# A change to a kernel

A Trainium2 kernel in raw Bass. Each change is traced through the code before it is run; then its result is given, and at the end why.

## The inputs

From the reference program:

~~~python
kernel_name = 'mk_cond_seq_d2_seqx_r4_29cc88'
~~~

The reference program's inputs, by name, type and shape:

~~~text
x: float32 [2, 1024, 288]
cond_1152: float32 [2, 288]
L0_cond_P: float32 [288, 64]
L0_cond_W: float32 [2016, 288]
L0_cond_b: float32 [2016]
L1_cond_qkv_w: float32 [288, 864]
L1_cond_qkv_b: float32 [864]
L1_cond_proj_w: float32 [288, 288]
L1_cond_proj_b: float32 [288]
L1_cond_fc1_w: float32 [288, 1152]
L1_cond_fc1_b: float32 [1152]
L1_cond_fc2_w: float32 [1152, 288]
L1_cond_fc2_b: float32 [288]
L1_cond_ada_w: float32 [288, 1728]
L1_cond_ada_b: float32 [1728]
~~~

## The kernel

This version passes the check below. Parts that the changes do not touch are left out, as marked.

~~~python
from contextlib import ExitStack
import concourse.bass as bass
from concourse import mybir
F32 = mybir.dt.float32
F16 = mybir.dt.float16
ALU = mybir.AluOpType
ACT = mybir.ActivationFunctionType
AX = mybir.AxisListType
B, T, D = 2, 1024, 288
R = 64
H, DH = 16, 18
MLP = 4 * D
P = 128
# ... lines 14 to 17 left out
BLK = ((0, 128), (128, 128), (256, 32))
# ... lines 19 to 25 left out
def build(nc, x, c, pmat, wskew, bskew, qkv_w, qkv_b, proj_w, proj_b, fc1_w, fc1_b, fc2_w, fc2_b, ada_w, ada_b, out):
    with ExitStack() as ctx:
        def sb(name, shape, dt=F32):
            return ctx.enter_context(nc.sbuf_tensor(name, shape, dt))
        def sem(name):
            return ctx.enter_context(nc.semaphore(name))
        psum = ctx.enter_context(nc.psum_tensor("psum", [P, 8, 512], F32))
        bank = [psum[:, i, :] for i in range(8)]
# ... lines 34 to 62 left out
        MOD = sb("MOD", [P, 4, 3, B])
        ident = sb("ident", [P, P])
# ... lines 65 to 69 left out
        def part(rows, *dims):
            n = 1
            for d in dims:
                n *= d
            a = scratch[0:rows, used[0]:used[0] + n]
            used[0] += n
            if len(dims) == 2:
                a = a.rearrange("p (a b) -> p a b", a=dims[0])
            if len(dims) == 3:
                a = a.rearrange("p (a b c) -> p a b c", a=dims[0], b=dims[1])
            return a
        VR = part(WROWS, 2, B, WTILES)
        BR = part(WROWS, WTILES)
        ADAB = part(1, 6 * D)
        below = part(P, R + 2)
        lowrow = sb("lowrow", [P, 1])
        primed = sb("primed", [P, 1])
        TWO = part(R, R)
        II = part(P, P)
        PS = part(P, 3, R)
        PT2 = part(P, D)
        CT = part(P, 3, B)
        SC = part(P, 3, 3, B)
        GA = part(P, 2 * R + 2)
        RI = part(P, R + 2)
# ... lines 95 to 101 stand in the diff
        UP = part(R, B, R)
        NEGI = part(P, R)
        XX = part(P, 2 * R)
        YY = part(P, 2, 2 * R)
        T1 = part(P, R)
        NTs = part(P, R)
        o = 4 * 2112
        assert used[0] <= o
        GATEB = scratch[0:1, o:o + 2 * D].rearrange("p (g n) -> p g n", g=2)
        SC32 = scratch[:, o + 2 * D:o + 2 * D + 96].rearrange("p (b n) -> p b n", b=3)
        ST = sb("ST", [P, 2, 8, NT])
        MV = sb("MV", [P, 2, NT, 2])
        BN = sb("BN", [P, 2, 6])
        MX = sb("MX", [P, NCH, 64])
        MRT = sb("MRT", [64, NCH, P], F16)
        RD = sb("RD", [P, 2, 2, 16])
# ... lines 118 to 130 left out
        HQ = stage[:, 0:4096].bitcast(F16).rearrange("p (a w h e c) -> p a w h e c", a=2, w=2, h=H, e=2)
# ... lines 132 to 142 left out
        vd = nc.dram_tensor("skew_entries", [B, NSKEW], F32, kind="Internal").ap()
        values_d = nc.dram_tensor("value_rows", [2 * NCH, 8, 2, 16, D], F32, kind="Internal").ap()
        in_p, in_c, in_w, in_br, in_ada, in_adab = (sem(n) for n in ("in_p", "in_c", "in_w", "in_br", "in_ada", "in_adab"))
        in_b2, x_bias = sem("in_b2"), sem("x_bias")
        in_wq, in_wp, in_w1, in_w2 = (sem(n) for n in ("in_wq", "in_wp", "in_w1", "in_w2"))
        in_x = [sem(f"in_x{i}") for i in range(NCH)]
        consts = sem("consts")
        dense = sem("dense")
        pool_step = sem("pool_step")
        ct_clear = sem("ct_clear")
        silu_e = sem("silu_e")
# ... lines 154 to 160 stand in the diff
        a_row, a_sign, two_ready = sem("a_row"), sem("a_sign"), sem("two_ready")
        fill_ready, fill_done = sem("fill_ready"), sem("fill_done")
        skew_psum, skew_ready = sem("skew_psum"), sem("skew_ready")
        exp_psum, exp_sb = sem("exp_psum"), sem("exp_sb")
        diag, root, basis = sem("diag"), sem("root"), sem("basis")
        rot_psum, rot_sb, z_split = sem("rot_psum"), sem("rot_sb"), sem("z_split")
        delta_ready, x_rot = sem("delta_ready"), sem("x_rot")
        weights = sem("weights")
        folded = sem("folded")
        mod_part = sem("mod_part")
        bn_s, stats, root2, scales = sem("bn_s"), sem("stats"), sem("root2"), sem("scales")
# ... lines 172 to 184 left out
        s_ready, exp_done = sem("s_ready"), sem("exp_done")
        pv_ready, o_sum, o_norm = (sem(n) for n in ("pv_ready", "o_sum", "o_norm"))
        proj_ready, proj_mul, x_mid = sem("proj_ready"), sem("proj_mul"), sem("x_mid")
        fc1_ready, gelu_sb, g_high, g_low = sem("fc1_ready"), sem("gelu_sb"), sem("g_high"), sem("g_low")
        fc2_ready, y_mul, y_ready = sem("fc2_ready"), sem("y_mul"), sem("y_ready")
        y_out = [sem(f"y_out{i}") for i in range(6)]
        xn_main = sem("xn_main")
        vg_clear, ot_ready, o_turned = sem("vg_clear"), sem("ot_ready"), sem("o_turned")
        PIV = [bank[0], bank[1]]
        SPREAD = [bank[2], bank[5]]
# ... lines 195 to 201 stand in the diff
        work = ["P'", (0, 0), (0, 1), (0, 2), (2, 0), (2, 1), (2, 2), (1, 0), (1, 1), (1, 2), (3, 0), (3, 1), (3, 2),
                "ada 0", "ada 1", (0, 3), (1, 3), "mod"]
        A_STEP = {"P'": 3, "ada 0": 1, "mod": 2, "ada 1": 1}
        ZT_AT = 34
        ADA_ROWS = ((0, 1, 3, 4), (2, 5))
        FG = len(work) - 1
        NFILL = FG + 5
        XDONE = [work.index((i + 2, 2)) + 1 for i in range(2)]
        pieces = []
        for n, w in enumerate(work):
            pieces += [(n, p_) for p_ in range({"P'": 6, "mod": 3}.get(w, 4 if w[0] == "a" else 6 if w[1] == 3 else 4))]
        last_piece = {n: i for i, (n, _) in enumerate(pieces)}
        ROWS_AT = 4
        PRELUDE, KEEP, SHORT, THIN = 2, 320, 192, 96
        LAG = 2
        EXP_AT = 44
        piece_at, k, short, thin = [], 7, set(range(ROWS_AT, ROWS_AT + 3)), set()
        for n, w in enumerate(work):
# ... lines 220 to 241 left out
        TRB = [bank[0], bank[1]]
        TR3 = [bank[0], bank[1], bank[4]]
        TR0 = [bank[0], bank[1], bank[7]]
        QB = [bank[7], bank[5], bank[6]]
        MXB, OB, PO = [bank[3], bank[4]], [bank[2], bank[7]], [bank[5], bank[6]]
        SB = [[bank[0], bank[1]], MXB]
        FB = [bank[2], bank[3], bank[4]]
        YB = [bank[5], bank[6]]
# ... lines 250 to 252 left out
        UB, CB = [bank[2], bank[5]], [bank[6], bank[7]]
# ... lines 254 to 261 left out
        for pr in range(2 * NCH - 1):
            for k, at in enumerate((6, 6, 7, 8, 9, 9, 10, 11)):
                slots.setdefault(6 * pr + at, []).append(len(jobs))
# ... lines 265 to 270 left out
        JOB = {j: i for i, j in enumerate(jobs)}
# ... lines 272 to 289 left out
        def operand(s_, c_, w, g, rows):
            b, u = divmod(s_, 16)
            pr, v = divmod(4 * u + g, 16)
            at = 16 * P * pr + P * v
            return QKT[b][R * c_:R * c_ + rows, w, at:at + P]
# ... lines 295 to 299 left out
        def _(sp):
            for b, (r0, n) in enumerate(BLK):
                sp.dma_start(PS[0:n, b, :], pmat[r0:r0 + n, :]).then_inc(in_p, 16)
            sp.wait_ge(ct_clear, 1)
            for b, (r0, n) in enumerate(BLK):
                sp.dma_start(CT[0:n, b, :], c[:, r0:r0 + n].rearrange("b p -> p b"), allow_slow_non_contiguous=True).then_inc(in_c, 16)
# ... lines 306 to 310 left out
            def staged(w, bias, dst, s_):
# ... lines 312 to 314 left out
                for g in range(2):
                    sp.dma_start(dst[96 + g:97 + g, 2, :], bias.rearrange("(a n) -> a n", a=1)).then_inc(s_, 16)
# ... lines 317 to 319 left out
            for b, (r0, n) in enumerate(BLK):
                sp.dma_start(ADA[0:n, b, :], ada_w[r0:r0 + n, :]).then_inc(in_ada, 16)
# ... lines 322 to 328 left out
            for i in range(0, R - 1, 2):
                at, rows = i * (2 * R - 1 - i) // 2, min(2, R - 1 - i)
                src = bass.AP(tensor=vd.tensor, offset=vd.offset + at, ap=[[R - 2 - i, rows], [NSKEW, B], [1, R - 1 - i]])
                sp.dma_start(UP[i:i + rows, :, i + 1:R], src, allow_slow_non_contiguous=True).then_inc(up_in, 16)
# ... lines 333 to 350 left out
            def max_row(n):
# ... lines 352 to 355 left out
                for c_ in range(2):
                    at = 32 * P * (n % 2)
                    row = QKT[n // 2][R * c_ + MROWS:R * c_ + MROWS + 1, 0, at:at + 32 * P]
# ... lines 359 to 372 left out
            for t in range(NT):
                sp.wait_ge(y_ready, t + 1)
                sp.dma_start(out[t // 8].rearrange("(p a) d -> p a d", a=8)[:, t % 8, :], YT[:, t % 6, :]).then_inc(y_out[t % 6], 16)
            for j in range(6):
                sp.wait_ge(y_out[j], 16 * len(range(j, NT, 6)))
        @block.gpsimd
        def _(pool):
            steps = [0]
            def chain(ins):
                steps[0] += 1
                ins.then_inc(pool_step, 1)
                pool.wait_ge(pool_step, steps[0])
            pool.memset(CT[:, :, :], 0.0).then_inc(ct_clear, 1)
            chain(pool.memset(ident[:, :], 0.0))
            chain(pool.memset(below[:, :], -1.0))
            chain(pool.memset(GA[LOWER, :], 0.0))
            chain(pool.affine_select(out=ident[:, :], in_=ident[:, :], compare_op=ALU.not_equal, fill=1.0, base=0,
                                     pattern=[[-1, P]], channel_multiplier=1))
            for g in range(2):
                half = below[R * g:R * g + R, :]
                chain(pool.affine_select(out=half, in_=half, compare_op=ALU.is_gt, fill=0.0, base=LAG * g,
                                         pattern=[[-1, R + 2]], channel_multiplier=1))
            chain(pool.memset(SC32[:, :, :], 0.0))
            chain(pool.memset(ones[:, :], 1.0))
            chain(pool.tensor_scalar(TWO, ident[0:R, 0:R], 2.0, None, ALU.mult))
            pool.tensor_copy(GA[UPPER, R:2 * R], ident[0:R, 0:R]).then_inc(consts, 1)
            pool.wait_ge(consts, 1)
            for g in range(2):
                at = slice(R * g, R * g + R)
                chain(pool.tensor_scalar(NEGI[at, :], ident[at, at], -1.0, None, ALU.mult))
            pool.memset(UP[:, :, :], 0.0).then_inc(up_clear, 1)
            for g in range(2):
                for h in range(2):
                    chain(pool.tensor_copy(II[R * g:R * g + R, R * h:R * h + R], ident[R * g:R * g + R, R * g:R * g + R]))
            chain(pool.tensor_copy(order.rearrange("p (v m) -> p v m", v=16), ident.rearrange("p (m v) -> p v m", m=8)))
            chain(pool.tensor_copy(ident16[:, :], ident[:, :]))
            pool.memset(MOD[:, :, :, :], 0.0).then_inc(consts, 1)
            pool.wait_ge(consts, 2)
            chain(pool.memset(lowrow[:, :], 0.0))
            chain(pool.memset(lowrow[64:P, :], -1.0))
            chain(pool.affine_select(out=lowrow[96:P, :], in_=lowrow[96:P, :], compare_op=ALU.not_equal, fill=0.0, base=0,
                                     pattern=[[0, 1]], channel_multiplier=1))
            for src, dst, n, s_ in ((SWQ, WQ, 3 * D, in_wq), (SW1, W1, MLP, in_w1)):
                pool.wait_ge(s_, 96)
                chain(pool.tensor_scalar(src[:, 0:2, :], src[:, 0:2, :], FINE, None, ALU.mult))
                chain(pool.tensor_copy(dst[:, 0:2, :], src[:, 0:2, :]))
                pool.tensor_tensor(dst[:, 2:4, :], src[:, 0:2, :], dst[:, 0:2, :], ALU.subtract).then_inc(weights, 1)
                r = slice(0, 98)
                chain(pool.tensor_scalar(src[r, 2, :], src[r, 2, :], FINE, None, ALU.mult))
                chain(pool.tensor_copy(dst[r, 4, :], src[r, 2, :]))
                chain(pool.tensor_scalar(dst[r, 4, :], dst[r, 4, :], lowrow[r, :], None, ALU.mult))
                pool.tensor_tensor(dst[r, 4, :], src[r, 2, :], dst[r, 4, :], ALU.add).then_inc(weights, 1)
            pool.wait_ge(in_w2, 16)
            chain(pool.tensor_scalar(SW2, SW2, FINE, None, ALU.mult))
            chain(pool.tensor_copy(W2[:, 0], SW2))
            pool.tensor_tensor(W2[:, 1], SW2, W2[:, 0], ALU.subtract).then_inc(weights, 1)
            chain(pool.tensor_copy(TOK, ident[:, 0:8]))
            for j in range(1, 16):
                chain(pool.tensor_tensor(TOK, TOK, ident[:, 8 * j:8 * j + 8], ALU.add))
            for i in range(TPC):
                a_, e = divmod(i, 2)
                hot = TOK.unsqueeze(1).broadcast_to([P, H, 8])
                chain(pool.tensor_scalar(HQ[:, a_, 0, :, e, HALVES:MROWS], hot, MASK[0], None, ALU.mult))
                chain(pool.tensor_scalar(HQ[:, a_, 1, :, e, HALVES:MROWS], hot, -MASK[1], MASK[1], ALU.mult, ALU.add))
                chain(pool.memset(HQ[:, a_, 0, :, e, MROWS:R], 0.0))
                pool.memset(HQ[:, a_, 1, :, e, MROWS:R], MROW).then_inc(att_const, 1)
                pool.wait_ge(att_const, i + 1)
            for i in range(2):
                cols = slice(CH * i, CH * i + CH)
                pool.wait_ge(fill_done, work.index((i, 3)) + 1)
                chain(pool.tensor_copy(ZS[:, 0, cols], ZT[:, cols]))
                pool.tensor_tensor(ZS[:, 1, cols], ZT[:, cols], ZS[:, 0, cols], ALU.subtract).then_inc(z_split, 1)
# ... lines 445 to 456 left out
            for b in range(B):
                r = slice(0, 98)
                chain(pool.tensor_tensor(WPG[:, 0:2, :], SWP[:, 0:2, :], GATE0[:, b, :].unsqueeze(1).broadcast_to([P, 2, D]), ALU.mult))
                chain(pool.tensor_copy(WP[:, b, 0:2, :], WPG[:, 0:2, :]))
                pool.tensor_tensor(WP[:, b, 2:4, :], WPG[:, 0:2, :], WP[:, b, 0:2, :], ALU.subtract).then_inc(folded, 1)
                chain(pool.tensor_tensor(WPG[r, 2, :], SWP[r, 2, :], GATE0[r, b, :], ALU.mult))
                chain(pool.tensor_copy(WP[r, b, 4, :], WPG[r, 2, :]))
                chain(pool.tensor_scalar(WP[r, b, 4, :], WP[r, b, 4, :], lowrow[r, :], None, ALU.mult))
                pool.tensor_tensor(WP[r, b, 4, :], WPG[r, 2, :], WP[r, b, 4, :], ALU.add).then_inc(folded, 1)
# ... lines 466 to 473 left out
            for b in range(B):
                chain(pool.tensor_scalar(GB2[:, b, :], GATE[:, b, :], FINE * FINE, None, ALU.mult))
                chain(pool.tensor_tensor(GB2[:, b, :], GB2[:, b, :], B2ALL, ALU.mult))
            for t in range(NT):
                pool.wait_ge(proj_mul, t + 1)
                pool.tensor_tensor(X[:, t, :], X[:, t, :], YT[:, t % 6, :], ALU.add).then_inc(x_mid, 1)
            for t in range(NT):
                pool.wait_ge(xn_main, TPC * (NCH + t // TPC) + t % TPC + 1)
                pool.wait_ge(g_low, NF * min(t // TPC + 1, TPC - 1) + 2 * (t % TPC) + 1)
                pool.tensor_tensor(X[:, t, :], X[:, t, :], GB2[:, t // 8, :], ALU.add).then_inc(x_bias, 1)
        @block.tensor
        def _(pe):
            def clock(out, left, cols):
                pe.matmul(out[:, 0:cols], left, left[:, 0:1].broadcast_to([P, cols]), start=True, stop=True)
            pe.wait_ge(dense, 1)
            for _ in range(PRELUDE):
                clock(FILL[1], XX[:, :], CH)
            pe.wait_ge(in_p, 48)
# ... lines 492 to 503 stand in the diff
                    h, b = divmod(p_, 3)
                    r0, k = BLK[b]
                    mm = pe.matmul(f[R * h:R * h + R, r0:r0 + k], PS[0:k, b, :], ident[0:k, 0:k], start=True, stop=True)
                elif work[n] == "mod":
                    if p_ == 0:
                        pe.wait_ge(fill_done, work.index("ada 0") + 1)
                    r0, k = BLK[p_]
                    mm = pe.transpose(f[0:k, P * p_:P * p_ + P], AD[:, 0, r0:r0 + k], ident[:, :])
                elif work[n][0] == "a":
                    if p_ == 0:
# ... lines 514 to 516 left out
                    for j, v in enumerate(ADA_ROWS[int(work[n][-1])]):
                        o_, cols = f[32 * j:32 * j + 32, 0:D], slice(D * v, D * v + D)
                        if p_ < 3:
                            k = BLK[p_][1]
                            mm = pe.matmul(o_, SC32[0:k, p_, :], ADA[0:k, p_, cols], start=(p_ == 0), stop=False)
                        else:
                            bias = GATEB[:, j, :] if work[n] == "ada 1" else ADAB[:, cols]
                            mm = pe.matmul(o_, ones[0:1, 0:32], bias, start=False, stop=True)
                elif work[n][1] < 3:
                    i, b = work[n]
                    if b == 0 and p_ == 0:
                        pe.wait_ge(in_x[i], 16)
                    r0, k = BLK[b]
                    mm = pe.transpose(f[0:k, P * p_:P * p_ + P], X[:, TPC * i + p_, r0:r0 + k], ident[:, :])
                else:
                    i = work[n][0]
                    if p_ == 0:
                        pe.wait_ge(fill_done, XDONE[i])
                    q, b = divmod(p_, 3)
                    r0, k = BLK[b]
                    for h in range(2):
                        c0 = CH * (i + 2 * h) + 2 * P * q
                        mm = pe.matmul(f[R * h:R * h + R, 2 * P * q:2 * P * (q + 1)], PS[0:k, b, :],
                                       XT[0:k, b, c0:c0 + 2 * P], start=(b == 0), stop=(b == 2))
                if pieces[last_piece[n]] == (n, p_):
                    mm.then_inc(fill_ready, 1)
            def gate(n):
                f = MISC
                pe.wait_ge(fill_done, n)
                g, b = divmod(n - FG - 1, 2)
                row = 32 * g + b
                pe.matmul(f[:, 0:D], ident[0:R, row:row + 1].broadcast_to([R, P]), AD[0:R, 1, :], start=True, stop=True).then_inc(fill_ready, 1)
            def skew_matrix():
                pe.wait_ge(consts, 2)
                pe.wait_ge(up_in, 16 * (R // 2))
                pe.matmul(IIP, ident[:, :], II[:, :], start=True, stop=True)
                for b in range(B):
                    o_ = EXPM[R * b:R * b + R, 0:R]
                    pe.matmul(o_, ident[0:R, 0:R], UP[:, b, :], start=True, stop=False)
                    mm = pe.matmul(o_, UP[:, b, :], NEGI[UPPER, :], start=False, stop=True)
                mm.then_inc(skew_psum, 1)
            def exp_step(n):
                if n == 0:
                    pe.wait_ge(skew_ready, 2)
                pe.wait_ge(exp_sb, n + 1)
                src = YY[:, n % 2, :]
                for h in range(2):
                    cols = slice(R * h, R * h + R)
                    for b in range(B):
                        g = slice(R * b, R * b + R)
                        lhs = (XX if n < 3 else src)[g, R - R * h:2 * R - R * h]
                        mm = pe.matmul(EXPM[g, cols], lhs, src[g, cols], start=True, stop=True)
                mm.then_inc(exp_psum, 1)
            for k in range(LAST):
                j = k - LAG
                out = PIV[k % 2][LOWER, 0:R + 1]
                if 2 <= k <= R:
                    pe.wait_ge(row_ready, k - 1)
                if 0 <= j < R - 1:
                    pe.matmul(out, ident[LOWER, R + j:R + j + 1].broadcast_to([R, R]), ROWS[LOWER, j % 4, :], start=True, stop=False)
                if k < R:
                    pe.wait_ge(new, k + 2)
# ... lines 579 to 588 stand in the diff
                if k < R:
                    out = EXPM if k < EXP_AT else SPREAD[1]
                    if k in short or k in thin:
                        clock(out[0:32, :], ident[:, 0:32], SHORT if k in short else THIN)
                    else:
                        clock(out, ident[:, :], KEEP)
                if 0 <= k - EXP_AT - 2 < NEXP:
                    exp_step(k - EXP_AT - 2)
                for i, (n, p_) in enumerate(pieces):
                    if piece_at[i] == k:
                        filler(n, p_)
                if k == ROWS_AT:
                    pe.wait_ge(silu, 1)
                for i in range(2 * (k - ROWS_AT), 2 * (k - ROWS_AT) + 2):
                    if 0 <= i < 6:
                        b, kb = divmod(i, 3)
                        r0, n = BLK[kb]
                        mm = pe.matmul(SPREAD[b][:, r0:r0 + n], SC32[0:n, kb, b:b + 1].broadcast_to([n, P]), ident[0:n, 0:n],
                                       start=True, stop=True)
                        if i == 5:
                            pe.wait_ge(in_br, 16)
                            mm = pe.matmul(BRP, ident[0:WROWS, 0:WROWS], BR, start=True, stop=True)
# ... lines 611 to 614 left out
            def kept(t):
                if t == 1:
                    pe.wait_ge(fill_done, FG + 1)
                pe.matmul(XB[t][:, 0:D], ident[:, :], X[:, t, :], start=True, stop=False)
# ... lines 619 to 622 left out
            last = YY[:, NEXP % 2, :]
            for b in range(B):
                g = slice(R * b, R * b + R)
                mm = pe.matmul(EXPM[g, 0:R], last[g, R:2 * R], V2[g, :], start=True, stop=True)
            mm.then_inc(rot_psum, 1)
            pe.wait_ge(a_sign, R)
            kept(2)
            pe.wait_ge(rot_sb, 1)
            for b in range(B):
                g = slice(R * b, R * b + R)
                mm = pe.matmul(ROTP[g, 0:R], T1[g, :], V2[g, :], start=True, stop=True)
            mm.then_inc(rot_psum, 1)
            clock(PIV[1], ident[:, :], 2 * P)
            pe.wait_ge(rot_sb, 2)
            for b in range(B):
                g = slice(R * b, R * b + R)
                mm = pe.matmul(PIV[0][g, 0:D], NTs[g, :], PT2[g, :], start=True, stop=True)
            mm.then_inc(rot_psum, 1)
            clock(PIV[1], ident[:, :], 2 * P)
            pe.wait_ge(rot_sb, 3)
            pe.wait_ge(z_split, 2)
            def delta(t, parts=slice(0, 3)):
# ... lines 645 to 649 left out
                g = slice(R * b, R * b + R)
                out = XB[t] if t < TPC else FILL[t % 2]
# ... lines 652 to 657 left out
            def turn(n, blocks=(0, 1, 2)):
# ... lines 659 to 661 left out
                for b in blocks:
                    r0, k = BLK[b]
# ... lines 664 to 669 left out
                    for j in range(TPC):
                        cols = slice(P * j, P * j + P)
                        rows = 96 if b == 2 else P
# ... lines 673 to 676 left out
                        if n < NCH:
                            mm = pe.transpose(f[0:rows, cols], XN[:, n % 2, j, r0:r0 + rows], order[:, :])
                            continue
                        if not attended:
                            mm = pe.transpose(f[0:rows, cols], XN[:, n % 2, j, r0:r0 + rows], ident[:, :])
                            continue
                        at = D * (TPC * (n - NCH) + j) + r0
                        if b < 2:
                            mm = pe.transpose(f[:, cols], stage[:, at:at + P], ident[:, :])
                        else:
                            for g in range(3):
                                mm = pe.matmul(f[32 * g:32 * g + 32, cols], stage[:, at:at + 32], ident[:, :], start=True, stop=True)
# ... lines 689 to 704 left out
            def max_turn(out, n):
                pe.wait_ge(mx_used, 8 * (n + 1))
                return pe.transpose(out[0:64, 0:P], MX[:, n, :], ident[:, :])
# ... lines 708 to 730 left out
            def qkv(gu):
# ... lines 732 to 741 left out
                for p_, (a_, w_, r) in enumerate(PARTS):
                    if gu % NQ == 0 and p_ == 6:
                        pe.wait_ge(split_done, 3 * n + 3)
                    mm = pe.matmul(UB[gu % 2][:, 0:D], HT[0:r, n % 2, a_, P * a:P * a + P], WQ[0:r, w_, D * w:D * w + D],
                                   start=(p_ == 0), stop=(p_ == 6))
                mm.then_inc(qk_ready, 1)
            for t, parts in ((0, slice(0, 2)), (1, slice(0, 2)), (0, slice(2, 3)), (1, slice(2, 3)), (2, slice(0, 3)), (3, slice(0, 3))):
                delta(t, parts)
            for _ in range(3):
                clock(PIV[1], ident[:, :], 2 * P)
            for t in range(TPC, TPC + 2):
                delta(t)
                clock(PIV[1], ident[:, :], 2 * P)
# ... lines 755 to 796 left out
            def turn_values(w):
# ... lines 798 to 801 left out
                for c_ in range(2):
                    pe.wait_ge(ot_ready, 2 * w + c_ + 1)
                    for q in range(4):
                        mm = pe.transpose(OB[c_][:, P * q:P * q + P], OT[c_][:, P * q:P * q + P], ident[:, :])
# ... lines 806 to 826 left out
            def project(n):
# ... lines 828 to 830 left out
                for j in range(TPC):
# ... lines 832 to 834 left out
                    for p_, (a_, w_, r) in enumerate(PARTS):
                        if j == 0 and p_ == 6:
                            pe.wait_ge(split_done, 3 * n + 3)
                        mm = pe.matmul(QB[t % 3][:, 0:D], HT[0:r, n % 2, a_, P * j:P * j + P], WP[0:r, t // 8, w_, :], start=(p_ == 0), stop=(p_ == 6))
# ... lines 839 to 843 left out
            def fc1(n):
# ... lines 845 to 847 left out
                for m in range(NF):
# ... lines 849 to 855 left out
                    for p_, (a_, w_, r) in enumerate(PARTS):
                        if m == 0 and p_ == 6:
                            pe.wait_ge(split_done, 3 * n + 3)
                        mm = pe.matmul(FB[idx % 3], W1[0:r, w_, P * m:P * m + P], HT[0:r, n % 2, a_, :], start=(p_ == 0), stop=(p_ == 6))
                    mm.then_inc(fc1_ready, 1)
            def fc2(n, j):
# ... lines 862 to 868 left out
                cols = slice(P * j, P * j + P)
# ... lines 870 to 880 left out
        def _(act):
            act.wait_ge(in_c, 48)
            act.activation(SC[:, 0], CT[:, :, :], ACT.Exp, scale=-1.0).then_inc(silu_e, 1)
            def fill_out(n):
                act.wait_ge(fill_ready, n + 1)
                f = FILL[n % 2] if n <= FG else MISC
# ... lines 887 to 893 left out
                elif work[n] == "mod":
                    act.wait_ge(consts, 2)
                    fv = f[:, 0:3 * P].rearrange("p (m v b) -> p v m b", m=3, v=4)[:, :, :, 0:B]
                    for q in range(2):
                        cp = act.activation(MOD[:, q:4:2, 0:2, :], fv[:, q:4:2, 0:2, :], ACT.Copy, scale=FINE, bias=FINE * q)
                        for rep in range(3):
                            cp = act.activation(MOD[32 * rep:32 * rep + 32, q:4:2, 2, :], fv[0:32, q:4:2, 2, :], ACT.Copy, scale=FINE, bias=FINE * q)
                            if rep < 2 or q == 0:
                                cp.then_inc(mod_part, 1)
                elif work[n][0] == "a":
                    g = int(work[n][-1])
                    rows = 32 * len(ADA_ROWS[g])
                    cp = act.copy(AD[0:rows, g, :], f[0:rows, 0:D])
                else:
                    i, b = work[n]
                    if b < 3:
                        k = BLK[b][1]
                        cp = act.copy(XT[0:k, b, CH * i:CH * i + CH], f[0:k, :])
                    else:
                        act.wait_ge(v_all, 1)
# ... lines 914 to 925 stand in the diff
                if k == EXP_AT:
                    act.wait_ge(skew_psum, 1)
                    for h in range(2):
                        act.mul(XX[:, R * h:R * h + R], EXPM[:, 0:R], (1 - 2 * h) * 2.0 ** -SQUARINGS).then_inc(skew_ready, 1)
            act.wait_ge(diag, 1)
            act.activation(dg[:, 2:3], dg[:, 0:1], ACT.Sqrt, scale=1.0).then_inc(root, 1)
            act.wait_ge(root, 4)
            act.mul(V2[LOWER, :], GA[UPPER, R:2 * R], dg[:, 5:6]).then_inc(basis, 1)
            def norm_root(q):
                l, t0, k = NORMS[q]
                act.wait_ge(stats, q + 1)
                act.activation(ST[:, l, 1, t0:t0 + k], ST[:, l, 0, t0:t0 + k], ACT.Sqrt).then_inc(root2, 1)
            def turn_out(n, l, blocks=(0, 1, 2)):
# ... lines 939 to 946 left out
                for b in blocks:
                    idx = 3 * n + b
                    act.wait_ge(tr_ready, idx + 1)
                    rows = 96 if b == 2 else P
                    batch = (n % NCH) // 2
                    src, high = (TR3[b] if l is None else TR0[b] if n == 0 else TRB[idx % 2])[0:rows, :], HT[0:rows, n % 2, 4 if b == 2 else b, :]
# ... lines 953 to 957 left out
                    full = T32[0:rows, idx % 2, :]
                    for dst, s_ in ((full, t32_ready), (high, cast_done)):
                        act.activation(dst, src, ACT.Identity, scale=MOD[0:rows, 2 * l + 1, b, batch:batch + 1],
                                       bias=MOD[0:rows, 2 * l, b, batch:batch + 1]).then_inc(s_, 1)
            def high(gu):
# ... lines 963 to 977 left out
                act.mul(dst[:, :, 0:2, :] if w else dst[:, :, 0:3:2, :], src.unsqueeze(2).broadcast_to([P, H, 2, DH]),
# ... lines 979 to 1015 left out
            def exponentials(s_):
# ... lines 1017 to 1019 left out
                act.activation(E[:, s_ % 2, :, :], psum[:, 3:5, :] if s_ > PAIRED and s_ % 2 else psum[:, 0:2, :], ACT.Exp, scale=DH ** -0.5 / (QSCALE * QSCALE)).then_inc(exp_done, 1)
# ... lines 1021 to 1041 left out
            act.activation(primed[:, :], ones[:, 0:1], ACT.Sqrt)
# ... lines 1043 to 1053 left out
            def gelu(n):
                for m in range(NF):
# ... lines 1056 to 1063 left out
                    act.activation(G32[:, idx % 2, :], FB[idx % 3], ACT.Gelu, scale=1.0 / (FINE * FINE)).then_inc(gelu_sb, 1)
# ... lines 1065 to 1067 left out
        def _(dve):
            dve.memset(XX[:, :], 1.0).then_inc(dense, 1)
            dve.wait_ge(consts, 1)
            dve.wait_ge(in_p, 48)
            dve.tensor_copy(GA[LOWER, LAG:R + LAG], PS[0:R, 0, :]).then_inc(new, 1)
            dve.wait_ge(gram, 1)
            dve.tensor_copy(GA[UPPER, 0:R], EXPM[0:R, 0:R]).then_inc(new, 1)
            def silu_cond():
                dve.wait_ge(silu_e, 1)
                dve.tensor_scalar(SC[:, 1], SC[:, 0], 1.0, None, ALU.add).then_inc(silu_e, 1)
                dve.wait_ge(silu_e, 2)
                dve.reciprocal(SC[:, 2], SC[:, 1]).then_inc(silu_e, 1)
                dve.wait_ge(silu_e, 3)
                dve.tensor_tensor(SC32[:, :, 0:B], SC[:, 2], CT[:, :, :], ALU.mult).then_inc(silu, 1)
            def skew_entries(k):
                for n in skew_now(k):
                    if n == 0:
                        dve.wait_ge(in_w, 16)
                        dve.wait_ge(row_psum, 2)
                    if n >= 4:
                        dve.wait_ge(v_sum, n - 3)
# ... lines 1089 to 1097 stand in the diff
                    dve.wait_ge(skew_ready, 2)
                    op = dve.scalar_tensor_tensor(out=dst, in0=XX[:, :], scalar=0.25, in1=IIP, op0=ALU.mult, op1=ALU.add)
                else:
                    dve.wait_ge(exp_psum, n + 1)
                    if n < 2:
                        op = dve.scalar_tensor_tensor(out=dst, in0=EXPM[:, 0:2 * R], scalar=1.0 / (3 - n), in1=II[:, :], op0=ALU.mult, op1=ALU.add)
                    elif n == 2:
                        op = dve.tensor_copy(dst, EXPM[:, 0:2 * R])
                    else:
                        dve.wait_ge(exp_sb, n + 1)
                        op = dve.scalar_tensor_tensor(out=dst, in0=YY[:, n % 2, :], scalar=2.0, in1=EXPM[:, 0:2 * R], op0=ALU.mult, op1=ALU.add)
# ... lines 1109 to 1115 stand in the diff
                    at = slice(R if k == R else 0, P if k >= LAG else R)
                    if k < R:
                        dve.wait_ge(piv_row, k + 1)
                    if k >= LAG:
# ... lines 1120 to 1133 stand in the diff
                if k == V_END:
                    dve.wait_ge(v_sum, B * WTILES)
                    dve.tensor_tensor(VR[:, 1], VR[:, 0], BRP.unsqueeze(1).broadcast_to([WROWS, B, WTILES]), ALU.add).then_inc(v_all, 1)
                if -1 <= k - EXP_AT - 2 < NEXP:
                    exp_out(k - EXP_AT - 2)
                if k == R - 1:
                    dve.wait_ge(piv_inv, R)
                    dve.tensor_tensor_reduce(DJ, RI[UPPER, 0:R], ident[0:R, 0:R], 0.25, 0.0, ALU.mult, ALU.add, dg[:, 0:1]).then_inc(diag, 1)
            dve.wait_ge(root, 1)
            dve.reciprocal(dg[:, 3:4], dg[:, 2:3]).then_inc(root, 1)
            dve.wait_ge(a_sign, R)
            dve.tensor_reduce(dg[:, 1:2], SG[LOWER, :], AX.X, ALU.add).then_inc(diag, 1)
            dve.wait_ge(root, 2)
# ... lines 1147 to 1153 stand in the diff
            dve.wait_ge(rot_psum, 1)
            dve.tensor_copy(T1[:, :], EXPM[:, 0:R]).then_inc(rot_sb, 1)
            dve.wait_ge(rot_psum, 2)
            dve.tensor_copy(NTs[:, :], ROTP[:, 0:R]).then_inc(rot_sb, 1)
            dve.wait_ge(rot_psum, 3)
            dve.tensor_scalar(ROT[:, 0, :], PIV[0][:, 0:D], RANGE, None, ALU.mult).then_inc(rot_sb, 1)
            dve.wait_ge(rot_sb, 3)
            dve.scalar_tensor_tensor(out=ROT[:, 1, :], in0=PIV[0][:, 0:D], scalar=RANGE, in1=ROT[:, 0, :],
                                     op0=ALU.mult, op1=ALU.subtract).then_inc(rot_sb, 1)
            def stat(l, t):
# ... lines 1164 to 1169 left out
            def norm_var(q):
                l, t0, k = NORMS[q]
                dve.wait_ge(bn_s, 2 * (NT * l + t0 + k))
                dve.tensor_scalar(ST[:, l, 0, t0:t0 + k], MV[:, l, t0:t0 + k, 1], EPS, None, ALU.add).then_inc(stats, 1)
            def norm_scales(q):
# ... lines 1175 to 1180 left out
                dve.tensor_tensor(s_[:, 3, :], s_[:, 2, :], s_[:, 2, :], ALU.mult).then_inc(scales, 1)
                dve.wait_ge(scales, 5 * q + 2)
                dve.tensor_tensor(s_[:, 4, :], s_[:, 3, :], s_[:, 0, :], ALU.mult).then_inc(scales, 1)
                dve.wait_ge(scales, 5 * q + 3)
                dve.tensor_scalar(s_[:, 5, :], s_[:, 4, :], -0.5, 1.5, ALU.mult, ALU.add).then_inc(scales, 1)
                dve.wait_ge(scales, 5 * q + 4)
                dve.tensor_tensor(s_[:, 6, :], s_[:, 5, :], s_[:, 2, :], ALU.mult).then_inc(scales, 1)
                dve.wait_ge(scales, 5 * q + 5)
            def source(n, l, tiles=range(TPC)):
                if 2 <= n < NCH or n >= 2 * NCH + 2:
                    dve.wait_ge(tr_ready, 3 * n - 3)
                for j in tiles:
                    t = TPC * (n % NCH) + j
                    dve.tensor_scalar(XN[:, n % 2, j, 0:D], X[:, t, :], MV[:, l, t, 0:1], ST[:, l, 6, t:t + 1],
                                      ALU.subtract, ALU.mult).then_inc(xn_main, 1)
# ... lines 1196 to 1198 left out
                dve.tensor_copy(XN[:, n % 2, :, D:DX].rearrange("p t (a c) -> p t a c", a=2),
                                XN[:, n % 2, :, D - 32:D].unsqueeze(2).broadcast_to([P, TPC, 2, 32])).then_inc(xn_ready, 1)
            def split(n, blocks=(0, 1, 2)):
                for b in blocks:
                    idx = 3 * n + b
                    dve.wait_ge(cast_done, idx + 1)
                    rows = slice(32, 64) if b == 2 else slice(0, P)
                    low = HT[rows, n % 2, 4 if b == 2 else 2 + b, :]
                    high = HT[rows, n % 2, 4 if b == 2 else b, :]
                    if NCH <= n < 2 * NCH:
                        dve.scalar_tensor_tensor(out=low, in0=TR3[b][rows, :], scalar=FINE, in1=high,
                                                 op0=ALU.mult, op1=ALU.subtract).then_inc(split_done, 1)
                    else:
                        dve.wait_ge(t32_ready, 3 * modulated(n) + b + 1)
                        dve.tensor_tensor(low, T32[rows, idx % 2, :], high, ALU.subtract).then_inc(split_done, 1)
# ... lines 1214 to 1219 left out
            def rotated(t, measured=True):
                dve.wait_ge(delta_ready, t + 1)
                dve.tensor_tensor(X[:, t, :], FILL[t % 2][:, 0:D], X[:, t, :], ALU.add).then_inc(x_rot, 1)
# ... lines 1223 to 1245 left out
            def low(gu):
# ... lines 1247 to 1252 left out
                rows = HQ[:, pr % 2, w, :, e]
                dve.scalar_tensor_tensor(out=rows[:, :, 2 * DH:3 * DH] if w else rows[:, :, DH:2 * DH], in0=src,
                                         scalar=QSCALE / (FINE * FINE), in1=rows[:, :, 0:DH],
                                         op0=ALU.mult, op1=ALU.subtract).then_inc(qk_low, 1)
# ... lines 1257 to 1287 left out
            def normalise(w):
# ... lines 1289 to 1293 left out
                for c_ in range(2):
# ... lines 1295 to 1301 left out
                    dve.tensor_tensor(AO[:, b, :, :, TPC * (n % 2) + 2 * c_ + q, :],
                                      po[:, :, 0:DH].rearrange("p (a e) d -> p a e d", e=2),
                                      RD[:, w % 2, c_, :].rearrange("p (a e) -> p a e", e=2).unsqueeze(3).broadcast_to([P, 8, 2, DH]),
                                      ALU.mult).then_inc(o_norm, 1)
# ... lines 1306 to 1341 left out
            def gelu_split(n):
                c_ = n - 2 * NCH
                for m in range(NF):
# ... lines 1345 to 1353 left out
                    dve.tensor_scalar(GT[c_ % 2][:, 0, m, :], G32[:, idx % 2, :], FINE, None, ALU.mult).then_inc(g_high, 1)
                    dve.wait_ge(g_high, idx + 1)
                    dve.scalar_tensor_tensor(out=GT[c_ % 2][:, 1, m, :], in0=G32[:, idx % 2, :], scalar=FINE,
                                             in1=GT[c_ % 2][:, 0, m, :], op0=ALU.mult, op1=ALU.subtract).then_inc(g_low, 1)
# ... lines 1358 to 1365 left out
            def result(n, j):
# ... lines 1367 to 1370 left out
                dve.tensor_tensor(YT[:, t % 6, :], YB[t % 2][:, 0:D], GATE[:, t // 8, :], ALU.mult).then_inc(y_mul, 1)
                dve.wait_ge(y_mul, t + 1)
                dve.wait_ge(x_bias, t + 1)
                dve.tensor_tensor(YT[:, t % 6, :], YT[:, t % 6, :], X[:, t, :], ALU.add).then_inc(y_ready, 1)
# ... lines 1375 to 1397 left out
~~~

## The check

Each version is built for the chip and then run in the instruction-level simulator with its race detector on. The run must end, and the outputs must be finite and agree with the reference within bounds. A version can fail by a data race, a semaphore race, a deadlock, NaN or inf, wrong values, a read of memory that it has not written, or a refusal by the build. The simulator fills memory that was never written with NaN and refuses most reads of bytes that still belong to an earlier tile.

## Change 1, to the kernel above

~~~diff
--- before.py
+++ after.py
@@ -95,7 +95,9 @@
         SG = part(P, R)
         RHO = part(R, R)
         ROWS = part(P, 4, R + 1)
-        CO = part(P, R + 2)
+        CO = part(P, R + 2, 2)
+        DB = part(P, 2)
+        nudge = part(P, 2)
         DJ = part(R, R)
         dg = part(R, 8)
         V2 = part(P, R)
@@ -154,7 +156,7 @@
         silu = sem("silu")
         row_psum = sem("row_psum")
         v_sum, v_all, v_out_done, up_clear, up_in = sem("v_sum"), sem("v_all"), sem("v_out_done"), sem("up_clear"), sem("up_in")
-        gram = sem("gram")
+        gram, base_ready = sem("gram"), sem("base_ready")
         state0 = sem("state0")
         piv_row, piv_inv, coef, new = sem("piv_row"), sem("piv_inv"), sem("coef"), sem("new")
         rho_ready, row_ready = sem("rho_ready"), sem("row_ready")
@@ -195,7 +197,7 @@
         FILL = [bank[3], bank[4]]
         EXPM = bank[6]
         MISC = bank[7]
-        TWOP, BELOW, IIP, ROTP = MISC[R:P, 0:R], MISC[:, 2 * R:3 * R + 2], bank[2][:, 0:2 * R], bank[5]
+        TWOP, IIP, ROTP = MISC[R:P, 0:R], bank[2][:, 0:2 * R], bank[5]
         UPPER, LOWER = slice(0, R), slice(R, P)
         XB = [bank[2], bank[3], bank[7], bank[4]]
         BRP = SPREAD[1][0:WROWS, D:D + WTILES]
@@ -492,12 +494,19 @@
             for b, (r0, n) in enumerate(BLK):
                 mm = pe.matmul(EXPM[0:R, 0:R], PS[0:n, b, :], PS[0:n, b, :], start=(b == 0), stop=(b == 2))
             mm.then_inc(gram, 1)
+            for b, (r0, n) in enumerate(BLK):
+                mm = pe.matmul(FILL[0][LOWER, 0:R], PS[0:n, b, :], PS[0:n, b, :], start=(b == 0), stop=(b == 2))
+            mm.then_inc(gram, 1)
             pe.wait_ge(consts, 1)
             pe.matmul(TWOP, ident[0:R, 0:R], TWO, start=True, stop=True)
-            pe.matmul(BELOW, ident[:, :], below[:, :], start=True, stop=True).then_inc(two_ready, 1)
+            for i in range(2):
+                mm = pe.matmul(PIV[i][:, 2 * R:3 * R + 2], ident[:, :], below[:, :], start=True, stop=True)
+            mm.then_inc(two_ready, 1)
             clock(FILL[1], XX[:, :], KEEP)
             def filler(n, p_):
                 f = FILL[n % 2]
+                if n == 0 and p_ == 0:
+                    pe.wait_ge(gram, 3)
                 if p_ == 0 and n >= 2:
                     pe.wait_ge(fill_done, n - 1)
                 if work[n] == "P'":
@@ -579,10 +588,7 @@
                     pe.matmul(PIV[k % 2][UPPER, 0:R + 1], ident[UPPER, k:k + 1].broadcast_to([R, R]), GA[UPPER, k:R + k + 1],
                               start=True, stop=True).then_inc(piv_row, 1)
                 if 0 <= j < R - 1:
-                    if k == LAG:
-                        pe.wait_ge(consts, 2)
                     pe.wait_ge(new, k + 2)
-                    pe.matmul(out, NEGI[LOWER, j:j + 1].broadcast_to([R, R]), GA[LOWER, k:R + k + 1], start=False, stop=False)
                     pe.wait_ge(a_sign, j + 1)
                     pe.matmul(out, SG[LOWER, j:j + 1].broadcast_to([R, R]), GA[LOWER, k:R + k + 1],
                               start=False, stop=True).then_inc(a_row, 1)
@@ -914,12 +920,23 @@
                         cp = act.mul(ZT[:, CH * i:CH * i + CH], f[:, :], 1.0 / RANGE)
                 cp.then_inc(fill_done, 1)
             for k in range(LAST + 1):
+                if LAG <= k <= R:
+                    j = k - LAG + 1
+                    act.wait_ge(base_ready, k)
+                    act.wait_ge(coef, k + 1)
+                    act.activation(SG[LOWER, j:j + 1], CO[LOWER, k, 0:1], ACT.Sign, scale=NEGI[LOWER, j:j + 1],
+                                   bias=DB[LOWER, k % 2:k % 2 + 1]).then_inc(a_sign, 1)
+                if 1 <= k < R:
+                    act.wait_ge(rho_ready, k)
+                    act.wait_ge(new, k + 2)
+                    act.activation(ROWS[LOWER, (k - 1) % 4, :], PIV[(k - 1) % 2][UPPER, 0:R + 1], ACT.Copy, scale=RHO[:, k - 1:k]).then_inc(row_ready, 1)
                 if k < R - 1:
                     act.wait_ge(piv_inv, k + 1)
                     act.activation(RHO[:, k:k + 1], RI[UPPER, k:k + 1], ACT.Sqrt, scale=1.0).then_inc(rho_ready, 1)
-                    act.wait_ge(rho_ready, k + 1)
-                    act.wait_ge(new, k + 3)
-                    act.activation(ROWS[LOWER, k % 4, :], PIV[k % 2][UPPER, 0:R + 1], ACT.Copy, scale=RHO[:, k:k + 1]).then_inc(row_ready, 1)
+                if k == 0:
+                    act.wait_ge(gram, 3)
+                    act.activation(nudge[LOWER, 1:2], nudge[LOWER, 0:1], ACT.Sqrt, scale=2.0 ** -46).then_inc(gram, 1)
+                    act.wait_ge(consts, 2)
                 for n, i in last_piece.items():
                     if piece_at[i] == k - 1:
                         fill_out(n)
@@ -1089,9 +1106,11 @@
                     t, b = divmod(n, B)
                     dve.tensor_tensor_reduce(JUNK[:, n % 4, :], WL[:, t, :], SPREAD[b][0:WROWS, 0:D], 1.0, 0.0, ALU.mult, ALU.add,
                                              VR[:, 0, b, t:t + 1]).then_inc(v_sum, 1)
-            def sign(j):
-                dve.scalar_tensor_tensor(out=SG[LOWER, j:j + 1], in0=GA[LOWER, j + LAG:j + LAG + 1], scalar=0.0, in1=TWOP[:, j:j + 1],
-                                         op0=ALU.is_ge, op1=ALU.mult).then_inc(a_sign, 1)
+            def sign_base(k):
+                if k == 1:
+                    dve.wait_ge(gram, 4)
+                dve.scalar_tensor_tensor(out=DB[LOWER, (k + 1) % 2:(k + 1) % 2 + 1], in0=GA[LOWER, k + 2:k + 3], scalar=nudge[LOWER, 1:2],
+                                         in1=ident[LOWER, R + k:R + k + 1], op0=ALU.add, op1=ALU.mult).then_inc(base_ready, 1)
             def exp_out(n):
                 dst = YY[:, (n + 1) % 2, :]
                 if n == -1:
@@ -1109,7 +1128,13 @@
                 op.then_inc(exp_sb, 1)
             dve.wait_ge(two_ready, 1)
             dve.wait_ge(new, 2)
-            sign(0)
+            dve.scalar_tensor_tensor(out=SG[LOWER, 1:2], in0=GA[LOWER, LAG:LAG + 1], scalar=0.0, in1=TWOP[:, 0:1],
+                                     op0=ALU.is_ge, op1=ALU.mult).then_inc(base_ready, 1)
+            dve.wait_ge(base_ready, 1)
+            dve.tensor_tensor(SG[LOWER, 0:1], SG[LOWER, 1:2], ident[LOWER, R:R + 1], ALU.subtract).then_inc(a_sign, 1)
+            dve.wait_ge(gram, 2)
+            dve.tensor_tensor_reduce(YY[LOWER, 0, 0:R], FILL[0][LOWER, 0:R], ident[LOWER, LOWER], 1.0, 0.0, ALU.mult, ALU.add,
+                                     nudge[LOWER, 0:1]).then_inc(gram, 1)
             for k in range(LAST):
                 j = k - LAG
                 if k <= R:
@@ -1120,14 +1145,15 @@
                         dve.wait_ge(a_row, j + 1)
                     dve.reciprocal(RI[at, k:k + 1], PIV[k % 2][at, 0:1]).then_inc(piv_inv, 1)
                     dve.wait_ge(piv_inv, k + 1)
-                    dve.scalar_tensor_tensor(out=CO[at, k:k + 1], in0=GA[at, k:k + 1], scalar=RI[at, k:k + 1], in1=BELOW[at, k:k + 1],
-                                             op0=ALU.mult, op1=ALU.mult).then_inc(coef, 1)
+                    mask = 2 * R + k
+                    dve.scalar_tensor_tensor(out=CO[at, k, :], in0=GA[at, k:k + 1].broadcast_to([at.stop - at.start, 2]), scalar=RI[at, k:k + 1],
+                                             in1=PIV[k % 2][at, 1:mask + 1:mask - 1], op0=ALU.mult, op1=ALU.mult).then_inc(coef, 1)
                     dve.wait_ge(coef, k + 1)
-                    dve.scalar_tensor_tensor(out=GA[at, k + 1:R + k + 1], in0=PIV[k % 2][at, 1:R + 1], scalar=CO[at, k:k + 1],
+                    dve.scalar_tensor_tensor(out=GA[at, k + 1:R + k + 1], in0=PIV[k % 2][at, 1:R + 1], scalar=CO[at, k, 1:2],
                                              in1=GA[at, k + 1:R + k + 1], op0=ALU.mult, op1=ALU.add).then_inc(new, 1)
                     dve.wait_ge(new, k + 3)
-                    if j >= 0:
-                        sign(j + 1)
+                    if 1 <= k < R:
+                        sign_base(k)
                 if k == 2:
                     silu_cond()
                 skew_entries(k)
@@ -1147,7 +1173,7 @@
             dve.tensor_scalar(dg[:, 4:5], dg[:, 3:4], dg[:, 0:1], dg[:, 2:3], ALU.mult, ALU.add).then_inc(root, 1)
             dve.wait_ge(root, 3)
             dve.wait_ge(diag, 2)
-            dve.scalar_tensor_tensor(out=dg[:, 5:6], in0=dg[:, 1:2], scalar=1.0, in1=dg[:, 4:5], op0=ALU.subtract, op1=ALU.mult).then_inc(root, 1)
+            dve.scalar_tensor_tensor(out=dg[:, 5:6], in0=dg[:, 1:2], scalar=1.0, in1=dg[:, 4:5], op0=ALU.mult, op1=ALU.mult).then_inc(root, 1)
             dve.wait_ge(root, 4)
             dve.wait_ge(new, R + 2)
             dve.tensor_scalar(V2[UPPER, :], GA[UPPER, R:2 * R], dg[:, 5:6], None, ALU.mult).then_inc(basis, 1)
~~~

### Trace

1. The hunks in order.
 - Scratch: CO becomes [P, 66, 2]; DB [P, 2] and nudge [P, 2] are new, 70 more floats per partition.
 - Semaphore `base_ready` is new.
 - BELOW leaves bank 7.
 - PE: a second Gram product into FILL[0][LOWER] (bank 3); the mask goes to columns 128..193 of PIV[0] and PIV[1] (banks 0, 1); the first filler waits `gram` 3.
 - PE loop: the NEGI matmul and its `consts` 2 wait are removed.
 - ACT: Sign writes SG; the ROWS copy moves one trip later; a Sqrt makes nudge; `consts` 2 is waited at k = 0.
 - DVE: `sign` becomes `sign_base`; SG column 0 is built apart; a reduce fills nudge; CO has two columns; the dg formula loses its subtraction.

2. Space: do 70 floats break `assert used[0] <= o`, with o = 8448? The printed parts come to roughly 4,100 floats plus VR and BR, whose constants are left out. Growth is 280 bytes per partition, so no finding here.

3. Strided operand: `1:mask+1:mask-1` with mask = 128+k. At k = 0 it names 1 and 128; at k = 2, 1 and 130; at k = 64, 1 and 192. Two elements each time, the second being mask column k. The mask fills 128..193. `in0` is a [n, 1] SBUF column broadcast to 2, and `in1` is the only PSUM tensor, as the Trainium skill's PSUM page requires. Both start at partition 0 or 64. Legal.

4. Does the mask survive the pivot matmuls with `start=True` in the same banks? The PSUM page states that such a matmul clears bits over the bank and quadrants, not data, and bytes it does not write stay readable. Pivot writes cover columns 0..64 only. Printed clocks inside the loop go to EXPM or SPREAD[1]. DVE waits `two_ready` 1, raised by the second mask matmul. The mask stands until PIV is reused after rot_sb 1, past DVE's k = 64.

5. Sign arithmetic. Old: SG column j was 2 or 0 and a NEGI matmul subtracted the row. New: SG is +1 or -1 in row j, so ROWS plus sign times the row is the same sum. For trip k, j = k-1. `sign_base(k-1)` gives (GA[:, k+1] + nudge) * ident[:, R+k-1], which is row k-1 = j. CO[k, 0] = GA[:, k] * RI * PIV[1], what the update takes from column k+1. The lower mask is -1 for p > k-2, so row k-1 is updated. NEGI supplies -1 in row j only. Hence Sign sees the updated diagonal at k+1 = j+LAG, as old `sign(j)` did, plus nudge. Other rows give Sign(0) = 0.

6. Nudge: the reduce of the Gram block with `ident[LOWER, LOWER]` is the squared column norm; Sqrt with 2^-46 gives norm * 2^-23. It keeps an exact zero positive, like `is_ge`. Only a diagonal of rounding size could flip. SG column 0: 2 or 0 minus 1. The dg line then must not subtract 1 again, and it multiplies by 1.0 instead.

7. Counts. `a_sign`: 1 from DVE, 63 from ACT at k = 2..64, total 64 = R, matching the two waits. `base_ready`: 1 plus k = 1..63, total 64; ACT at k = 2 waits 2, from `sign_base(1)`; at 64 waits 64. `row_ready`: k = 1..63 gives 63; PE at k = 64 waits 63.

8. Could `gram` or `a_sign` be met by the wrong increment? `gram`: PE 1 and 2, DVE 3 after waiting 2, ACT 4 after waiting 3: a chain. `a_sign`: DVE's increment precedes DVE's later `base_ready` and `coef` increments on one queue, strict FIFO by the skill, with each next op starting only when the pipe empties; ACT's first Sign needs both `base_ready` 2 and `coef` 3. The same chain orders ACT's overwrite of SG column 1 after DVE's temporary use of it.

9. DB has two slots. DVE at trip k writes (k+1)%2, last read by ACT at k-1. DVE first needs a_row k-1, which PE raises after `a_sign` k-1, ACT's Sign of trip k-1. At k = 5: slot 0, read at ACT trip 4, a_sign 4, a_row 4. Ordered. CO keeps one slot per k, read after `coef` k+1.

10. ROWS delay: does ACT's late read of PIV[(k-1)%2] meet PE's next write? ACT at k waits `new` k+2, end of DVE trip k-1, then raises row_ready k. PE at k+1, the next writer of that bank, waits row_ready k. DVE at trip k is on the other bank. No collision.

11. Deadlock: PE at k needs a_sign k-1, so ACT trip k-1, which needs coef k from DVE trip k-1, which needs PE trip k-1. No cycle there. ACT's tail work is now one trip closer to PE: at EXP_AT = 44 ACT waits skew_psum, and ACT trip 45 must Sign before PE trip 46. The call of `skew_matrix` is left out; DVE's exp_out(-1) at k = 45 needs skew_ready already, so a call by about trip 44 or 45 fits. The `v_all` wait likewise depends on V_END, left out; values feed UP before the skew step, so it appears early. The printed lines show no cycle.

12. Trip 0: ACT waits piv_inv 1, `gram` 3, then consts 2. DVE raised gram 3 before its loop, PE raised gram 2 before two_ready, and Pool reaches consts 2 with no ACT dependency. DVE waits gram 4 only at k = 1. All reachable.

13. Removed PE wait: who else relied on consts 2? `skew_matrix` has its own wait and ACT now waits it before reading NEGI. Ident, ones, TWO and below precede consts 1.

14. Bank 3: the DVE reduce reads FILL[0] after gram 2 and the first filler waits gram 3. The junk output YY[LOWER, 0] is rewritten by DVE at k = 45, after gram 4. TWOP in bank 7 is read once, before a_sign 1; `kept(2)` waits a_sign R.

15. Forecast: no fault found. The riskiest access is ACT's Sign reading a two-slot DB and CO across engines, closed by `act.wait_ge(base_ready, k)` and `act.wait_ge(coef, k + 1)` with the a_row chain. The remaining doubt is the unseen placement of the skew step.

Verdict before the run: it passes the check (chance of passing: 84 in 100).

### Result

The version passed the check. It also gave the right result on a Trainium2 chip.

## Why change 1 passed

A near version failed with a data race:

~~~text
PsumBankConflict: PSUM bank conflict (core 0): DVE READ(psum) and the earlier PE WRITE(psum) both use PSUM bank 6, partitions 64-95, and nothing orders them: the earlier instruction is PE instruction #13 and engine DVE is only synchronized with PE instructions through #10.
Prior Instruction I-606 :  PE Matmult out=[dt.float32@psum_set+3072:[[4096, 128], [1, 320]]] in=[dt.float32@ident_set:[[128, 128], [0, 320]], dt.float32@ident_set:[[128, 128], [1, 128]]] start_tensor_calc=True stop_tensor_calc=True tile_size=(128, 128) tile_position=(0, 0) 
[cut]
~~~

From that version to this one (the hunks that bear on the fault; 8 others are left out):

~~~diff
--- before.py
+++ after.py
@@ -496,12 +496,16 @@
             mm.then_inc(gram, 1)
             for b, (r0, n) in enumerate(BLK):
-                mm = pe.matmul(EXPM[LOWER, 0:R], PS[0:n, b, :], PS[0:n, b, :], start=(b == 0), stop=(b == 2))
+                mm = pe.matmul(FILL[0][LOWER, 0:R], PS[0:n, b, :], PS[0:n, b, :], start=(b == 0), stop=(b == 2))
             mm.then_inc(gram, 1)
             pe.wait_ge(consts, 1)
             pe.matmul(TWOP, ident[0:R, 0:R], TWO, start=True, stop=True)
-            pe.matmul(MISC[:, 2 * R:4 * R + 4], ident[:, :], below.rearrange("p k e -> p (k e)"), start=True, stop=True).then_inc(two_ready, 1)
+            for i in range(2):
+                mm = pe.matmul(PIV[i][:, 2 * R:3 * R + 2], ident[:, :], below[:, :], start=True, stop=True)
+            mm.then_inc(two_ready, 1)
             clock(FILL[1], XX[:, :], KEEP)
             def filler(n, p_):
                 f = FILL[n % 2]
+                if n == 0 and p_ == 0:
+                    pe.wait_ge(gram, 3)
                 if p_ == 0 and n >= 2:
                     pe.wait_ge(fill_done, n - 1)
@@ -1129,5 +1134,5 @@
             dve.tensor_tensor(SG[LOWER, 0:1], SG[LOWER, 1:2], ident[LOWER, R:R + 1], ALU.subtract).then_inc(a_sign, 1)
             dve.wait_ge(gram, 2)
-            dve.tensor_tensor_reduce(SG[LOWER, 1:R], EXPM[LOWER, 1:R], ident[LOWER, R + 1:P], 1.0, 0.0, ALU.mult, ALU.add,
+            dve.tensor_tensor_reduce(YY[LOWER, 0, 0:R], FILL[0][LOWER, 0:R], ident[LOWER, LOWER], 1.0, 0.0, ALU.mult, ALU.add,
                                      nudge[LOWER, 0:1]).then_inc(gram, 1)
             for k in range(LAST):
~~~

The easiest place to break was DVE's second Gram read, which feeds nudge. DVE waits `gram` 2, which orders the read after its PE producer only. Something must also hold back PE's next write to that bank.

In the near version the product sat in `EXPM[LOWER, 0:R]`, bank 6. PE's loop calls `clock(out, ident[:, :], KEEP)` with `out = EXPM` while `k < EXP_AT`. The message shows that write: offset 3072 = 6 × 512, 320 columns, ident for both operands. It is likely the trip 0 clock. Before it, PE waits `new` 2, which DVE raises before the reduce, so PE was free to write while DVE read.

Here the product is in `FILL[0][LOWER, 0:R]`, bank 3. The loop's clocks go to banks 6 and 5, and the clock just before the loop goes to `FILL[1]`, bank 4. The next printed writer of bank 3 is the first filler piece, held by `pe.wait_ge(gram, 3)`, which the reduce itself raises.

The first Gram copy from `EXPM[0:R, 0:R]` needed no such line, because it raises `new` 2, the count PE awaits before its first clock into `EXPM`.

The deciding rule is in the message and the PSUM page: two engines on one bank and quadrant need an order, whatever columns they use.

The trace in hindsight. The forecast was right. Step 14 decided it: "the first filler waits gram 3".

Step 8 says "each next op starting only when the pipe empties". The Trainium skill's VectorE page adds that a next op which is not held starts earlier. The chain `a_sign` 1, `a_row` 1, then DVE's `coef` 3 also orders ACT's overwrite of SG column 1. The step's conclusion holds.

The other counts recompute: `a_sign` 64, `base_ready` 64, `row_ready` 63, 70 added floats.

Steps 2 and 11 rested on left-out lines (VR and BR sizes, V_END, the `skew_matrix` call). The pass settles these in the simulator, and the correct chip run shows no hang.

To carry over. When a change parks a short-lived PSUM result in a bank that PE also uses for clock matmuls, find PE's next write to that bank and quadrant and check that it is ordered after the read (here by a wait on an increment raised by the reader), as well as that the reader waits on the producer.
